# A change to a kernel

A Trainium2 kernel in Tile for eight cores. Each change is traced through the code before it is run; then its result is given, and at the end why.

## The inputs

From the reference program:

~~~python
kernel_name = 'mk_prb_d1_jaxref_r4_92c536'
~~~

The reference program's inputs, by name, type and shape, before any split over the cores:

~~~text
L0_attn_x: bfloat16 [4, 1024, 256]
L0_attn_W_qkv: bfloat16 [256, 768]
L0_attn_b_qkv: bfloat16 [768]
L0_attn_W_out: bfloat16 [256, 256]
L0_attn_b_out: bfloat16 [256]
L0_ffn_w_gate: bfloat16 [16, 256]
L0_ffn_w1_e: bfloat16 [16, 128, 256]
L0_ffn_w3_e: bfloat16 [16, 128, 256]
L0_ffn_w2_e: bfloat16 [16, 256, 128]
L0_ffn_w1_s: bfloat16 [256, 256]
L0_ffn_w3_s: bfloat16 [256, 256]
L0_ffn_w2_s: bfloat16 [256, 256]
~~~

## The kernel

This version passes the check below. Parts that the changes do not touch are left out, as marked.

~~~python
import contextlib
import numpy as np
import ml_dtypes
import concourse.bass as bass
import concourse.tile as tile
from concourse import mybir
AF = mybir.ActivationFunctionType
OP = mybir.AluOpType
BF = mybir.dt.bfloat16
F32 = mybir.dt.float32
I32 = mybir.dt.int32
AX = mybir.AxisListType
ET = mybir.EngineType
C0 = 54.0
BMAX = 128.0
MMAX = 10.0
# ... lines 17 to 19 left out
def _tables():
# ... lines 21 to 23 left out
    for gg in range(2):
        for j in range(4):
            for r in range(16):
                src = 16 * (4 * gg + j)
# ... lines 28 to 34 left out
    cf = np.zeros((128, 16), np.float32)
# ... lines 36 to 43 left out
    tb = np.zeros((128, 2, 1024), np.float32)
    for p in range(128):
        tb[p, 0] = cos[p % 8]
        tb[p, 1] = sin[p % 8]
    return cb.astype(bf), cf, tb.astype(bf)
def kernel(tc: tile.TileContext, ins: dict, outs: list) -> None:
# ... lines 50 to 61 left out
    with contextlib.ExitStack() as es:
        cp = es.enter_context(tc.sbuf_pool(name="const", bufs=1))
        wk = es.enter_context(tc.sbuf_pool(name="work", bufs=3))
        pp = es.enter_context(tc.psum_pool(name="ps", bufs=2))
        dp = es.enter_context(tc.tile_pool(name="dram", bufs=1, space=bass.MemoryType.DRAM))
        BUFS = {"s": 2, "g": 1, "u": 1, "a0": 1, "a1": 1}
        def ps(shape, dtype, tag, name):
            return pp.tile(shape, dtype, tag=tag, bufs=BUFS[tag], name=name)
        xt = cp.tile([128, 8, 256], BF, name="xt")
        cb = cp.tile([128, NCB], BF, name="cb")
        brow = cp.tile([6, 128], BF, name="brow")
        cf = cp.tile([128, 16], F32, name="cf")
        wn = cp.tile([128, 2, 768], BF, name="wn")
        tb = cp.tile([128, 2, 1024], BF, name="tb")
# ... lines 76 to 82 left out
        xrT = cp.tile([128, 2, 512], BF, name="xrT")
        tq = cp.tile([128, 2, 512], BF, name="tq")
        xo = cp.tile([128, 4, 256], BF, name="xo")
        ones = cp.tile([128, 128], BF, name="ones")
        warm = cp.tile([128, 1], F32, name="warm")
        epst = cp.tile([128, 1], F32, name="epst")
        zb = cp.tile([128, 512], BF, name="zb")
# ... lines 90 to 95 stand in the diff
                eng.dma_start(out=xt[:, 2 * b : 2 * b + 2, :], in_=x2[b * 256 : (b + 1) * 256, :].rearrange("(t p) c -> p t c", p=128))
            nc.gpsimd.dma_start(out=cb[:], in_=cb_d[:, :])
            nc.gpsimd.dma_start(out=brow[:], in_=bqkv[:].rearrange("(o n) -> o n", n=128))
# ... lines 99 to 111 stand in the diff
            nc.gpsimd.dma_start(out=xo[:], in_=x2[bass.ds(own, 512), :].rearrange("(t p) c -> p t c", p=128))
            nc.sync.dma_start_transpose(out=xrT[:], in_=x2[bass.ds(own, 512), :])
            nc.sync.dma_start_transpose(out=wgT[:], in_=wg[:, :])
            nc.sync.dma_start_transpose(out=w1T[:, :, 2048:2304], in_=w1s[:, :])
            nc.sync.dma_start_transpose(out=w3T[:, :, 2048:2304], in_=w3s[:, :])
            nc.sync.dma_start_transpose(out=w2T[:, 16:18, :], in_=w2s[:, :])
            def swap(c0, c1):
                nc.sync.dma_start(out=wx[0:64, :, c0:c1], in_=w1T[64:128, :, c0:c1])
                nc.sync.dma_start(out=wx[64:128, :, c0:c1], in_=w3T[0:64, :, c0:c1])
# ... lines 121 to 130 left out
                    swap(q * 512 - 512, q * 512)
            swap(1536, 2048)
        ident = cb[:, 0:128]
        bm8 = cb[:, 640:648]
        def sel(gg, s):
            return cb[:, 128 + gg * 256 + s * 128 : 256 + gg * 256 + s * 128]
# ... lines 137 to 265 stand in the diff
                for i in range(12):
                    nc.tensor.matmul(pn[:, i, hg * 8 : hg * 8 + 8], lhsT=sq[hg][:, i * 128 : (i + 1) * 128], rhs=bm8, start=True, stop=True)
# ... lines 268 to 305 stand in the diff
            M = wk.tile([128, 4, 128], F32, name="M", bufs=1)
            nc.vector.memset(M[:], 0.0)
            for g in range(4):
                for j in range(4):
                    rs = slice(64 * (j // 2), 64 * (j // 2) + 64)
                    for qt in range(4):
                        sp = ps([128, 2, 512], F32, "s", "sp")
                        for hf in range(2):
                            nc.tensor.matmul(sp[:, hf, :], lhsT=Qz[rs, g, j % 2, qt * 128 : (qt + 1) * 128], rhs=Kf[rs, g, hf * 512 : (hf + 1) * 512], start=True, stop=True)
                        nc.vector.tensor_reduce(out=M[:, qt, 32 * j + 16 : 32 * j + 17], in_=sp[:].rearrange("p a b -> p (a b)"), axis=AX.X, op=OP.max)
                MT = ps([128, 512], F32, "g", "MT")
                for qt in range(4):
                    nc.tensor.transpose(MT[:, qt * 128 : (qt + 1) * 128], M[:, qt, :], idf[:])
                for jj in range(2):
                    nc.vector.scalar_tensor_tensor(out=Qz[:, g, jj, :], in0=MT[:], scalar=cf[:, 2 + jj : 3 + jj], in1=Qz[:, g, jj, :], op0=OP.mult, op1=OP.add)
        cbc = [cp.tile([128, 4, 2, 16, 32], BF, name=f"cbc{c}") for c in range(2)]
        def gate():
            pg = ps([128, 128], F32, "u", "pg")
            for i in range(4):
                for k in range(2):
# ... lines 326 to 340 stand in the diff
            yield
            V.tensor_tensor(out=lg[:], in0=pgs[:, 0:4, :], in1=lg[:], op=OP.subtract)
            yield
            V.tensor_tensor(out=lg[:], in0=lg[:], in1=ro[:].unsqueeze(2).to_broadcast([128, 4, 16]), op=OP.mult)
            yield
            nc.scalar.activation(out=lg[:], in_=lg[:], func=AF.Tanh, scale=0.5)
            sc = cp.tile([128, 4, 4, 4], F32, name="sc")
            scf = sc[:].rearrange("p t g e -> p (t g e)")
            V.tensor_scalar(out=scf, in0=lg[:].rearrange("p t e -> p (t e)"), scalar1=0.5, scalar2=0.5, op0=OP.mult, op1=OP.add)
            yield
# ... lines 351 to 353 left out
            V.tensor_tensor(out=hi[:], in0=s2[:, :, :, 0], in1=s2[:, :, :, 1], op=OP.max)
            yield
            V.tensor_tensor(out=lo[:], in0=s2[:, :, :, 0], in1=s2[:, :, :, 1], op=OP.min)
            yield
            V.tensor_tensor(out=lo[:], in0=hi[:], in1=lo[:], op=OP.add)
            yield
# ... lines 360 to 362 left out
            V.tensor_tensor(out=gt1[:], in0=lo[:, :, 0], in1=lo[:, :, 1], op=OP.max)
            yield
            V.tensor_tensor(out=gsf, in0=hi[:, :, 0], in1=hi[:, :, 1], op=OP.add)
            yield
            V.tensor_tensor(out=gsf, in0=gsf, in1=gt1[:], op=OP.max)
            yield
            rk = cp.tile([128, 4, 4], F32, name="rk")
            cmp_ = cp.tile([128, 4, 4], F32, name="cmp_")
            V.memset(rk[:], 0.0)
            yield
            for a in range(4):
                ga = gs[:, :, a : a + 1]
                if a > 0:
                    V.tensor_tensor(out=cmp_[:, :, 0:a], in0=ga.to_broadcast([128, 4, a]), in1=gs[:, :, 0:a], op=OP.is_gt)
# ... lines 377 to 396 left out
            for i in range(4):
                V.max(out=m8[:, i, :], in_=mk[:, i, :])
                yield
            V.memset(m8[:, :, 4:8], 0.0)
            yield
            for i in range(4):
                V.match_replace(out=rep[:, i, :], in_to_replace=m8[:, i, :], in_values=mk[:, i, :], imm_value=-2.0)
                yield
            cw = cp.tile([128, 4, 16], F32, name="cw")
            V.scalar_tensor_tensor(out=cw[:], in0=rep[:], scalar=-2.0, in1=sc[:].rearrange("p t g e -> p t (g e)"), op0=OP.is_equal, op1=OP.mult)
            yield
            cw4 = cw[:].rearrange("p t (g e) -> p t g e", e=4)
            V.tensor_tensor(out=cw4, in0=cw4, in1=al[:].unsqueeze(3).to_broadcast([128, 4, 4, 4]), op=OP.mult)
            yield
            ws = cp.tile([128, 4], F32, name="ws")
            V.tensor_reduce(out=ws[:], in_=cw[:], axis=AX.X, op=OP.add)
            yield
            V.tensor_scalar(out=ws[:], in0=ws[:], scalar1=1e-6, scalar2=2.0, op0=OP.add, op1=OP.mult)
            yield
            V.reciprocal(out=ws[:], in_=ws[:])
            yield
            cwb = cp.tile([128, 4, 16], BF, name="cwb")
            V.tensor_tensor(out=cwb[:], in0=cw[:], in1=ws[:].unsqueeze(2).to_broadcast([128, 4, 16]), op=OP.mult)
            yield
            cT = cp.tile([128, 2, 32], BF, name="cT")
            V.transpose(out=cT[:].rearrange("p c k -> p (c k)"), in_=cwb[:].rearrange("p t e -> p (t e)"))
            yield
            cd = dp.tile([2, 128, 32], BF, name="cd")
            G.dma_start(out=cd[:].rearrange("c r k -> r c k"), in_=cT[:])
            for c in range(2):
                G.dma_start(
                    out=cbc[c][:].rearrange("p a t e k -> p (a t e k)"),
                    in_=cd[c].rearrange("r k -> (r k)").rearrange("(o n) -> o n", o=1).to_broadcast([128, 4096]),
                )
        gate_ops = gate()
        def adv(k):
            for _ in range(k):
# ... lines 434 to 447 stand in the diff
            for k in range(2):
                nc.vector.tensor_scalar(out=bvT[:, k, :], in0=ones[:], scalar1=bcol[:, 4 + k : 5 + k], scalar2=None, op0=OP.mult)
        def residual():
            pbo = ps([128, 256], F32, "u", "pbo")
            for k in range(2):
                nc.tensor.matmul(pbo[:], lhsT=bvT[:, k, :], rhs=wo[:, k, :], start=(k == 0), stop=False)
            nc.tensor.matmul(pbo[:], lhsT=ones[0:1, :], rhs=bor[0:1, :], start=False, stop=True)
            brd = cp.tile([128, 256], F32, name="brd")
            nc.scalar.copy(out=brd[:], in_=pbo[:])
            for i in range(4):
                nc.gpsimd.tensor_tensor(out=xres[:, i, :], in0=xo[:, i, :], in1=brd[:], op=OP.add)
        def gu_mm(gp, up, e, a, ts):
            for kk in range(4):
                for r, dst in ((0, gp), (1, up)):
                    src, w = (xoT, (w1T, w3T)[r]) if kk % 2 == r else (xs, wx)
                    rs = slice(64 * r, 64 * r + 64)
                    nc.tensor.matmul(dst[:, a, :], lhsT=w[rs, kk // 2, e * 128 : (e + 1) * 128], rhs=src[rs, kk // 2, ts], start=(kk == 0), stop=(kk == 3))
        def silu_u(gp, up, out_, shape, comb):
            uc = wk.tile(shape, BF, name="uc")
            if comb is None:
                nc.vector.tensor_scalar(out=uc[:], in0=up[:], scalar1=0.5, scalar2=None, op0=OP.mult)
            else:
                nc.vector.tensor_tensor(
                    out=uc[:].rearrange("p e (a k) -> p a e k", k=32), in0=up[:].rearrange("p e (a k) -> p a e k", k=32), in1=comb, op=OP.mult
                )
            t = wk.tile(shape, BF, name="t")
            nc.scalar.activation(out=t[:], in_=gp[:], func=AF.Tanh, scale=0.5)
            gc = wk.tile(shape, BF, name="gc")
            nc.vector.tensor_tensor(out=gc[:], in0=gp[:], in1=uc[:], op=OP.mult)
            nc.vector.scalar_tensor_tensor(out=out_, in0=t[:], scalar=1.0, in1=gc[:], op0=OP.add, op1=OP.mult)
        fresh = [True, True]
        ytile = [None]
        def y_mm(h, a, ts, e):
            for r in range(2):
                rs = slice(64 * r, 64 * r + 64)
                nc.tensor.matmul(acc[r][:, 0:256], lhsT=h[rs, a, ts], rhs=w2T[rs, e, :], start=fresh[r], stop=True, skip_group_check=True)
                fresh[r] = False
        hsh = [cp.tile([128, 2, 256], BF, name=f"hsh{c}") for c in range(2)]
        class Shared:
            def __init__(self, c):
                self.c = c
            def first(self):
                self.gp = ps([128, 2, 256], F32, "g", "gps")
                self.up = ps([128, 2, 256], F32, "u", "ups")
                gu_mm(self.gp, self.up, 16, 0, slice(self.c * 256, (self.c + 1) * 256))
            def second(self):
                gu_mm(self.gp, self.up, 17, 1, slice(self.c * 256, (self.c + 1) * 256))
# ... lines 495 to 498 left out
        class Group:
            def __init__(self, n):
                self.t, self.q = n // 4, n % 4
                self.ts = slice(self.t * 128, self.t * 128 + 128)
            def first(self):
                self.gp = ps([128, 4, 128], F32, "g", "gp")
                self.up = ps([128, 4, 128], F32, "u", "up")
                for a in range(2):
                    gu_mm(self.gp, self.up, 4 * self.q + a, a, self.ts)
            def second(self):
# ... lines 509 to 515 stand in the diff
                ytile[0] = self.t
                if self.q == 0:
                    for a in range(2):
                        y_mm(hsh[self.t // 2], a, slice((self.t % 2) * 128, (self.t % 2) * 128 + 128), 16 + a)
                for a in range(4):
                    y_mm(self.h, a, slice(0, 128), 4 * self.q + a)
# ... lines 522 to 524 left out
        on = [cp.tile([128, nq, 256], BF, name=f"on{c}") for c, (_, nq) in enumerate(chunks)]
        its = [(c, w, kt) for c, (_, nq) in enumerate(chunks) for w in range(2 * nq) for kt in range(8)]
        ptile = {}
        def scores(n):
            c, w, kt = its[n]
            q0, nq = chunks[c]
            ng = 2 // nq
            s = ps([128, 2, 512], F32, "s", "s")
            for i in range(ng):
                g = w * ng + i
                for r in range(2):
                    rs = slice(64 * r, 64 * r + 64)
                    nc.tensor.matmul(
                        s[:, r, i * 256 : i * 256 + 512 // ng], lhsT=Kf[rs, g, kt * 128 : (kt + 1) * 128],
# ... lines 539 to 546 stand in the diff
            c, w, kt = its[n]
            nq = chunks[c][1]
            p = ptile.pop(n)
            for b in range(8):
                if nq == 2:
                    head, slot = 4 * w + b // 2, b
                else:
                    slot = 4 * (b // 2 % 2) + 2 * (b // 4) + b % 2
                    head = 8 * w + slot
                o = 256 + slot * 17
                for r in range(2):
                    rs = slice(64 * r, 64 * r + 64)
                    nc.tensor.matmul(acc[r][:, o : o + 17], lhsT=p[rs, b * 128 : (b + 1) * 128], rhs=Va[rs, kt, head, :], start=fresh[r], stop=True, skip_group_check=True)
                    fresh[r] = False
            if kt == 7:
                last = n == 63
                pa = wk.tile([128, 392], F32, name="pa", bufs=2)
                lo = 0 if ytile[0] is not None and not last else 256
                nc.vector.tensor_copy(out=pa[:, lo:], in_=acc[0][:, lo:392])
                nc.vector.tensor_tensor(out=pa[:, lo:], in0=acc[1][:, lo:392], in1=pa[:, lo:], op=OP.add)
                po_ = pa[:, 256:392].rearrange("p (j q d) -> p j q d", j=8 // nq, q=nq)
                rl = wk.tile([128, 8 // nq, nq], F32, name="rl")
                nc.vector.reciprocal(out=rl[:], in_=po_[:, :, :, 16])
                wd = 128 // nq
                for q in range(nq):
                    nc.vector.tensor_tensor(
                        out=on[c][:, q, w * wd : (w + 1) * wd].rearrange("p (j d) -> p j d", d=16), in0=po_[:, :, q, 0:16],
                        in1=rl[:, :, q : q + 1].to_broadcast([128, 8 // nq, 16]), op=OP.mult,
                    )
                if ytile[0] is not None and not last:
                    yx = xres[:, ytile[0], :]
                    nc.gpsimd.tensor_tensor(out=yx, in0=pa[:, 0:256], in1=yx, op=OP.add)
                    ytile[0] = None
                fresh[:] = [True, True]
        oTs = [cp.tile([128, 2, nq, 128], BF, name=f"oT{c}") for c, (_, nq) in enumerate(chunks)]
        def out_t(c, ks, tag):
            nq = chunks[c][1]
            pt2 = ps([128, len(ks), nq, 128], BF, tag, "pt2")
            for i, k in enumerate(ks):
                for q in range(nq):
                    nc.tensor.transpose(pt2[:, i, q, :], on[c][:, q, k * 128 : (k + 1) * 128], ident)
            return pt2
        def out_c(c, ks, pt2):
            nc.vector.tensor_copy(out=oTs[c][:, ks[0] : ks[-1] + 1], in_=pt2[:])
        def out_mm(c, ks, po):
            for q in range(chunks[c][1]):
                for k in ks:
                    nc.tensor.matmul(po[:, q, :], lhsT=oTs[c][:, k, q, :], rhs=wo[:, k, :], start=(k == 0), stop=(k == 1))
        def out_add(c, po):
            q0, nq = chunks[c]
            nc.vector.tensor_tensor(out=mine[c][:], in0=po[:], in1=xres[:, q0 : q0 + nq, :], op=OP.add)
        def out_a(c):
            out_c(c, (0, 1), out_t(c, (0, 1), "u"))
        def out_b(c):
            po = ps([128, chunks[c][1], 256], F32, "u", "po")
            out_mm(c, (0, 1), po)
            out_add(c, po)
            send(c)
        def send(c):
            q0, nq = chunks[c]
            with tc.collective(replica_groups=[list(range(8))], shared_outs=[every[c][:]], sems=1) as cc:
                (recv,) = cc.sems
                inc = cc.remote_dma_broadcast_einops(every[c][:], mine[c][:].rearrange("p q f -> p (q f)"), remote_sem=recv, repeat="R p f -> S p R f")
                cc.wait_inc(recv, inc, acquire=[every[c][:]])
# ... lines 611 to 638 stand in the diff
            at.setdefault(start[m], []).append((gr.second, 1))
            at.setdefault(start[m], []).append((gr.act, 2))
            if ready[m] is not None:
                at.setdefault(ready[m], []).append((gr.third, 1))
# ... lines 643 to 680 stand in the diff
~~~

## The check

Each version is built for the chip and then run in the instruction-level simulator with its race detector on. The run must end, and the outputs must be finite and agree with the reference within bounds. A version can fail by a data race, a semaphore race, a deadlock, NaN or inf, wrong values, a read of memory that it has not written, or a refusal by the build. The simulator fills memory that was never written with NaN and refuses most reads of bytes that still belong to an earlier tile. Tile gives a tile its slot at its first write; tiles of one tag take their slots in the order in which the code first writes them, while other ready work may be reordered; a deadlock over slots is found when the kernel is built.

## Change 1, to the kernel above

~~~diff
--- before.py
+++ after.py
@@ -90,6 +90,23 @@
         w1f = w1e[:, :, :].rearrange("e f h -> (e f) h")
         w3f = w3e[:, :, :].rearrange("e f h -> (e f) h")
         w2f = w2e[:, :, :].rearrange("e h f -> (e h) f")
+        mv = cp.tile([128, 8, 2], F32, name="mv")
+        rstd = cp.tile([128, 8], F32, name="rstd")
+        nmr = cp.tile([128, 8], F32, name="nmr")
+        xn = cp.tile([128, 8, 256], BF, name="xn")
+        mhalf = cp.tile([128, 4], F32, name="mhalf")
+        def root(b):
+            sl = slice(4 * b, 4 * b + 4)
+            nc.vector.tensor_scalar(out=rstd[:, sl], in0=mv[:, sl, 1], scalar1=1e-5, scalar2=None, op0=OP.add)
+            nc.gpsimd.tensor_tensor(out=rstd[:, sl], in0=rstd[:, sl], in1=mhalf[:], op=OP.pow)
+        def norm(b, tiles):
+            sl = slice(4 * b, 4 * b + 4)
+            nc.vector.scalar_tensor_tensor(out=nmr[:, sl], in0=mv[:, sl, 0], scalar=-1.0, in1=rstd[:, sl], op0=OP.mult, op1=OP.mult)
+            for i in tiles:
+                nc.vector.tensor_scalar(
+                    out=xn[:, i, :], in0=xt[:, i, :], scalar1=rstd[:, i : i + 1], scalar2=nmr[:, i : i + 1],
+                    op0=OP.mult, op1=OP.add,
+                )
         with tc.manual_schedule(engines={ET.SP, ET.Activation, ET.Pool, ET.DVE}):
             for b in range(4):
                 eng = (nc.sync, nc.scalar)[b % 2]
@@ -99,13 +116,24 @@
             nc.scalar.dma_start(out=cf[:], in_=cf_d[:, :])
             nc.scalar.dma_start(out=wn[:], in_=wqkv[:, :].rearrange("(k p) n -> p k n", p=128))
             nc.scalar.dma_start(out=tb[:], in_=tb_d[:, :, :])
-            nc.vector.memset(epst[:], 1e-5)
+            nc.vector.memset(epst[:], 0.0)
+            nc.vector.memset(mhalf[:], -0.5)
             nc.vector.memset(zb[:], 0.0)
             nc.vector.memset(ones[:], 1.0)
-            nc.scalar.activation(out=warm[:], in_=epst[:], func=AF.Sqrt)
+            nc.scalar.activation(out=warm[:], in_=epst[:], func=AF.Tanh)
             pid = nc.partition_id()
             half = pid % 2
             own = half * 512
+            st = cp.tile([128, 8, 6], F32, name="st")
+            for i in range(8):
+                nc.vector.bn_stats(out=st[:, i, :], in_=xt[:, i, :])
+                if i > 0:
+                    nc.vector.bn_aggr(out=mv[:, i - 1, :], in_=st[:, i - 1, :])
+                if i == 4:
+                    root(0)
+                    norm(0, range(0, 4))
+            nc.vector.bn_aggr(out=mv[:, 7, :], in_=st[:, 7, :])
+            root(1)
             nc.gpsimd.dma_start(out=tq[:], in_=tb_d[:, :, bass.ds(own, 512)])
             nc.gpsimd.dma_start(out=wo[:], in_=wout[:, :].rearrange("(k p) n -> p k n", p=128))
             nc.gpsimd.dma_start(out=bor[:], in_=bout[:].rearrange("(o n) -> o n", o=1))
@@ -137,129 +165,65 @@
         acc = [ps([128, 512], F32, f"a{r}", f"acc{r}") for r in range(2)]
         for r in range(2):
             nc.tensor.matmul(acc[r][:], lhsT=zb[64 * r : 64 * r + 64, 0:128], rhs=zb[64 * r : 64 * r + 64, :], start=True, stop=True)
-        mv = cp.tile([128, 8, 2], F32, name="mv")
-        rstd = cp.tile([128, 8], F32, name="rstd")
-        nmr = cp.tile([128, 8], F32, name="nmr")
-        xn = cp.tile([128, 8, 256], BF, name="xn")
         xnT = cp.tile([128, 2, 1024], BF, name="xnT")
         bcol = cp.tile([128, 8], F32, name="bcol")
-        with tc.manual_schedule(engines={ET.PE, ET.Activation, ET.DVE}):
-            def warmup(k):
-                for i in range(k):
-                    nc.tensor.matmul(acc[i % 2][:], lhsT=zb[:, 0:128], rhs=zb[:], start=True, stop=True)
-            warmup(28)
-            pb = ps([128, 8], BF, "s", "pb")
-            nc.tensor.transpose(pb[:, 0:6], brow[:], ident[0:6, 0:6])
-            st = cp.tile([128, 8, 6], F32, name="st")
-            def stats(i):
-                nc.vector.bn_stats(out=st[:, i, :], in_=xt[:, i, :])
-            def aggr(i):
-                nc.vector.bn_aggr(out=mv[:, i, :], in_=st[:, i, :])
-            def root(b):
-                sl = slice(4 * b, 4 * b + 4)
-                nc.scalar.activation(out=rstd[:, sl], in_=mv[:, sl, 1], func=AF.Sqrt, bias=epst[:])
-            def norm(b):
-                sl = slice(4 * b, 4 * b + 4)
-                nc.vector.reciprocal(out=rstd[:, sl], in_=rstd[:, sl])
-                nc.vector.scalar_tensor_tensor(out=nmr[:, sl], in0=mv[:, sl, 0], scalar=-1.0, in1=rstd[:, sl], op0=OP.mult, op1=OP.mult)
-                for i in range(4 * b, 4 * b + 4):
-                    nc.vector.tensor_scalar(
-                        out=xn[:, i, :], in0=xt[:, i, :], scalar1=rstd[:, i : i + 1], scalar2=nmr[:, i : i + 1],
-                        op0=OP.mult, op1=OP.add,
-                    )
-            def tpose(b):
-                for k in range(2):
-                    pt = ps([128, 512], BF, "gu"[k], "pt")
-                    for i in range(4):
-                        nc.tensor.transpose(pt[:, i * 128 : (i + 1) * 128], xn[:, 4 * b + i, k * 128 : (k + 1) * 128], ident)
-                    if b == 1 and k == 0:
-                        nc.vector.tensor_copy(out=xnT[:, k, b * 512 : (b + 1) * 512], in_=pt[:])
-                    else:
-                        nc.scalar.copy(out=xnT[:, k, b * 512 : (b + 1) * 512], in_=pt[:])
-            for i in range(6):
-                stats(i)
-                if i > 0:
-                    aggr(i - 1)
-                if i == 4:
-                    root(0)
-            norm(0)
-            tpose(0)
-            warmup(4)
-            for i in range(6, 8):
-                stats(i)
-                aggr(i - 1)
-            aggr(7)
-            root(1)
-            nc.scalar.activation(out=warm[:], in_=rstd[:, 7:8], func=AF.Tanh)
-            norm(1)
-            nc.vector.tensor_copy(out=bcol[:, 0:6], in_=pb[:, 0:6])
-            tpose(1)
         xoT = cp.tile([128, 2, 512], BF, name="xoT")
-        nc.vector.tensor_copy(out=xoT[:], in_=xnT[:, :, bass.ds(own, 512)])
         xs = cp.tile([128, 2, 512], BF, name="xs")
-        nc.gpsimd.dma_start(out=xs[0:64], in_=xoT[64:128])
-        nc.gpsimd.dma_start(out=xs[64:128], in_=xoT[0:64])
+        def warmup(k):
+            for i in range(k):
+                nc.tensor.matmul(acc[i % 2][:], lhsT=zb[:, 0:128], rhs=zb[:], start=True, stop=True)
+        def tpose(b):
+            for k in range(2):
+                pt = ps([128, 512], BF, "gu"[k], "pt")
+                for i in range(4):
+                    nc.tensor.transpose(pt[:, i * 128 : (i + 1) * 128], xn[:, 4 * b + i, k * 128 : (k + 1) * 128], ident)
+                if b == 1 and k == 0:
+                    nc.vector.tensor_copy(out=xnT[:, k, b * 512 : (b + 1) * 512], in_=pt[:])
+                else:
+                    nc.scalar.copy(out=xnT[:, k, b * 512 : (b + 1) * 512], in_=pt[:])
         Qz = cp.tile([128, 4, 2, 512], BF, name="Qz")
         Kf = cp.tile([128, 4, 1024], BF, name="Kf")
         sq = [cp.tile([128, 1536], BF, name=f"sq{h}") for h in range(2)]
-        ksum = cp.tile([128, 4], F32, name="ksum")
+        ksum = cp.tile([128, 4, 2], F32, name="ksum")
         mq = cp.tile([16, 4], F32, name="mq")
-        krs, qrs = {}, {}
-        def prep_a(hg):
-            kqb = wk.tile([128, 1536], BF, name="kqb", bufs=2)
-            kb, qb = kqb[:, 512:1536], kqb[:, 0:512]
-            kr = wk.tile([128, 2, 1024], BF, name="kr", bufs=2)
-            pk = ps([128, 2, 512], F32, "s", "pk")
-            for hf in range(2):
-                for k in range(2):
-                    nc.tensor.matmul(pk[:, hf, :], lhsT=wn[:, k, 256 + hg * 128 : 384 + hg * 128], rhs=xnT[:, k, hf * 512 : (hf + 1) * 512], start=(k == 0), stop=(k == 1))
-            pq = ps([128, 512], F32, "gu"[hg], "pq")
+        kqb = [cp.tile([128, 1536], BF, name=f"kqb{h}") for h in range(2)]
+        kr = [cp.tile([128, 2, 1024], BF, name=f"kr{h}") for h in range(2)]
+        qr = [cp.tile([128, 2, 512], BF, name=f"qr{h}") for h in range(2)]
+        Qf = [cp.tile([128, 512], BF, name=f"Qf{g}") for g in range(4)]
+        def kproj(hg, hf, dst):
             for k in range(2):
-                nc.tensor.matmul(pq[:], lhsT=wn[:, k, hg * 128 : (hg + 1) * 128], rhs=xoT[:, k, :], start=(k == 0), stop=(k == 1))
-            step = 512 if hg == 0 else 1024
-            for c0 in range(0, 1024, step):
-                hs = slice(c0, c0 + step)
-                nc.scalar.activation(out=kb[:, hs], in_=pk[:].rearrange("p a b -> p (a b)")[:, hs], func=AF.Identity, bias=bcol[:, 2 + hg : 3 + hg])
-                nc.vector.tensor_tensor(out=kr[:, :, hs], in0=kb[:, hs].unsqueeze(1).to_broadcast([128, 2, step]), in1=tb[:, :, hs], op=OP.mult)
-            nc.scalar.activation(out=qb, in_=pq[:], func=AF.Identity, bias=bcol[:, hg : hg + 1])
-            adv(hg)
-            qr = wk.tile([128, 2, 512], BF, name="qr", bufs=2)
-            nc.vector.tensor_tensor(out=qr[:], in0=qb.unsqueeze(1).to_broadcast([128, 2, 512]), in1=tq[:], op=OP.mult)
-            krs[hg], qrs[hg] = kr, qr
-            def squares():
-                nc.gpsimd.tensor_tensor(out=sq[hg][:], in0=kqb[:], in1=kqb[:], op=OP.mult)
-            return squares
-        def prep_b(hg):
-            kr, qr = krs[hg], qrs[hg]
-            pks = [ps([128, 2, 512], F32, "s", "pk2") for gg in range(2)]
-            for hf in range(2):
-                hs = slice(hf * 512, (hf + 1) * 512)
-                for s in range(2):
-                    for gg in range(2):
-                        rs = slice(64 * gg, 64 * gg + 64)
-                        nc.tensor.matmul(pks[gg][:, hf, :], lhsT=sel(gg, s)[rs], rhs=kr[rs, s, hs], start=(s == 0), stop=(s == 1))
-            pqs = [ps([128, 512], F32, "gu"[gg], "pq2") for gg in range(2)]
+                nc.tensor.matmul(dst, lhsT=wn[:, k, 256 + hg * 128 : 384 + hg * 128], rhs=xnT[:, k, hf * 512 : (hf + 1) * 512], start=(k == 0), stop=(k == 1))
+        def qproj(hg, dst):
+            for k in range(2):
+                nc.tensor.matmul(dst, lhsT=wn[:, k, hg * 128 : (hg + 1) * 128], rhs=xoT[:, k, :], start=(k == 0), stop=(k == 1))
+        def kbias(hg, hf, src):
+            nc.scalar.activation(out=kqb[hg][:, 512 + hf * 512 : 1024 + hf * 512], in_=src, func=AF.Identity, bias=bcol[:, 2 + hg : 3 + hg])
+        def qbias(hg, cs, src):
+            nc.scalar.activation(out=kqb[hg][:, cs], in_=src[:, cs], func=AF.Identity, bias=bcol[:, hg : hg + 1])
+        def krope(hg, hf):
+            hs = slice(hf * 512, hf * 512 + 512)
+            nc.vector.tensor_tensor(out=kr[hg][:, :, hs], in0=kqb[hg][:, 512 + hf * 512 : 1024 + hf * 512].unsqueeze(1).to_broadcast([128, 2, 512]), in1=tb[:, :, hs], op=OP.mult)
+        def qrope(hg, cs):
+            nc.vector.tensor_tensor(out=qr[hg][:, :, cs], in0=kqb[hg][:, cs].unsqueeze(1).to_broadcast([128, 2, cs.stop - cs.start]), in1=tq[:, :, cs], op=OP.mult)
+        def ksel(hg, hf, dsts):
             for s in range(2):
                 for gg in range(2):
                     rs = slice(64 * gg, 64 * gg + 64)
-                    nc.tensor.matmul(pqs[gg][:], lhsT=sel(gg, s)[rs], rhs=qr[rs, s, :], start=(s == 0), stop=(s == 1))
-            for gg in range(2):
-                g = 2 * hg + gg
-                nc.scalar.activation(out=Kf[:, g, :], in_=pks[gg][:].rearrange("p a b -> p (a b)"), func=AF.Identity, bias=cf[:, 5:6], accum_out=ksum[:, g : g + 1])
-                Qf = wk.tile([128, 512], BF, name="Qf", bufs=2)
-                if gg == 0:
-                    nc.vector.tensor_scalar(out=Qf[:], in0=pqs[gg][:], scalar1=cf[:, 4:5], scalar2=None, op0=OP.add)
-                else:
-                    nc.scalar.activation(out=Qf[:], in_=pqs[gg][:], func=AF.Identity, bias=cf[:, 4:5])
-                if gg == 0:
-                    adv(3)
-                if g == 3:
-                    return lambda jj: mask(g, jj, Qf)
-                for jj in range(2):
-                    mask(g, jj, Qf)
-                    adv(3)
-        def mask(g, jj, Qf):
-            nc.vector.tensor_scalar(out=Qz[:, g, jj, :], in0=Qf[:], scalar1=cf[:, jj : jj + 1], scalar2=None, op0=OP.mult)
+                    nc.tensor.matmul(dsts[gg], lhsT=sel(gg, s)[rs], rhs=kr[hg][rs, s, hf * 512 : hf * 512 + 512], start=(s == 0), stop=(s == 1))
+        def qsel(hg, cs, dsts):
+            for s in range(2):
+                for gg in range(2):
+                    rs = slice(64 * gg, 64 * gg + 64)
+                    nc.tensor.matmul(dsts[gg][:, cs], lhsT=sel(gg, s)[rs], rhs=qr[hg][rs, s, cs], start=(s == 0), stop=(s == 1))
+        def kfin(g, hf, src):
+            nc.scalar.activation(out=Kf[:, g, hf * 512 : hf * 512 + 512], in_=src, func=AF.Identity, bias=cf[:, 5:6], accum_out=ksum[:, g, hf : hf + 1])
+        def qfin(g, cs, src):
+            nc.vector.tensor_scalar(out=Qf[g][:, cs], in0=src[:, cs], scalar1=cf[:, 4:5], scalar2=None, op0=OP.add)
+        def mask(g, cs):
+            for jj in range(2):
+                nc.vector.tensor_scalar(out=Qz[:, g, jj, cs], in0=Qf[g][:, cs], scalar1=cf[:, jj : jj + 1], scalar2=None, op0=OP.mult)
+        def squares(hg):
+            nc.gpsimd.tensor_tensor(out=sq[hg][:], in0=kqb[hg][:], in1=kqb[hg][:], op=OP.mult)
         def guard_a():
             pn = ps([128, 12, 16], F32, "g", "pn")
             for hg in range(2):
@@ -268,38 +232,30 @@
             mx = cp.tile([128, 2, 16], BF, name="mx")
             nc.vector.tensor_reduce(out=mx[:, 0, :], in_=pn[:, 0:4, :].rearrange("p t h -> p h t"), axis=AX.X, op=OP.max)
             nc.vector.tensor_reduce(out=mx[:, 1, :], in_=pn[:, 4:12, :].rearrange("p t h -> p h t"), axis=AX.X, op=OP.max)
-            adv(3)
-            pnt = ps([16, 2, 128], BF, "u", "pnt")
-            for s in range(2):
-                nc.tensor.transpose(pnt[:, s, :], mx[:, s, :], ident)
-            nc.vector.tensor_reduce(out=mq[:, 0:2], in_=pnt[:], axis=AX.X, op=OP.max)
-        def guard_b(last_mask):
             ks2 = cp.tile([128, 4], BF, name="ks2")
             kss = cp.tile([128, 4], F32, name="kss")
-            nc.vector.tensor_scalar(out=kss[:], in0=ksum[:], scalar1=BMAX / MMAX / 1024.0, scalar2=None, op0=OP.mult)
-            adv(1)
+            nc.vector.tensor_tensor(out=kss[:], in0=ksum[:, :, 0], in1=ksum[:, :, 1], op=OP.add)
+            nc.vector.tensor_scalar(out=kss[:], in0=kss[:], scalar1=BMAX / MMAX / 1024.0, scalar2=None, op0=OP.mult)
             nc.vector.tensor_tensor(out=ks2[:], in0=kss[:], in1=kss[:], op=OP.mult)
-            pkb = ps([16, 8], F32, "s", "pkb")
+            return mx, ks2
+        def guard_b(mx, ks2):
+            pnt = ps([16, 512], BF, "u", "pnt")
+            for s in range(2):
+                nc.tensor.transpose(pnt[:, s * 128 : s * 128 + 128], mx[:, s, :], ident)
+            pkb = ps([16, 8], F32, "g", "pkb")
             for g in range(4):
                 nc.tensor.matmul(pkb[:, 0:1], lhsT=cb[:, 648 + g * 16 : 664 + g * 16], rhs=ks2[:, g : g + 1], start=(g == 0), stop=(g == 3))
-            last_mask(0)
+            nc.vector.tensor_reduce(out=mq[:, 0:2], in_=pnt[:, 0:256].rearrange("p (s n) -> p s n", s=2), axis=AX.X, op=OP.max)
             nc.vector.tensor_tensor(out=mq[:, 2:3], in0=mq[:, 1:2], in1=pkb[:, 0:1], op=OP.max)
-            adv(1)
             nc.vector.tensor_tensor(out=mq[:, 3:4], in0=mq[:, 0:1], in1=mq[:, 2:3], op=OP.mult)
-            adv(1)
             fl = cp.tile([16, 1], BF, name="fl")
             nc.vector.tensor_scalar(out=fl[:], in0=mq[:, 3:4], scalar1=(4.0 * BMAX) ** 2, scalar2=None, op0=OP.is_lt)
-            vproj(range(2, 4))
-            pf = ps([1, 8], F32, "s", "pf")
+            return fl
+        fi = cp.tile([1, 1], I32, name="fi")
+        def guard_c(fl):
+            pf = ps([1, 8], F32, "u", "pf")
             nc.tensor.matmul(pf[:, 0:1], lhsT=fl[:], rhs=ones[0:16, 0:1], start=True, stop=True)
-            last_mask(1)
-            fi = cp.tile([1, 1], I32, name="fi")
             nc.vector.tensor_copy(out=fi[:], in_=pf[:, 0:1])
-            return fi
-        def fallback(fi):
-            good = nc.values_load(fi[0:1, 0:1], engines=[ET.PE, ET.DVE], min_val=0, max_val=16)
-            with tc.If(good < 16, preferred_fallthrough_block=False):
-                true_max()
         def true_max():
             idf = wk.tile([128, 128], F32, name="idf", bufs=1)
             nc.vector.tensor_copy(out=idf[:], in_=ident)
@@ -326,15 +282,16 @@
                     nc.tensor.matmul(pg[:, i * 16 : (i + 1) * 16], lhsT=xrT[:, k, i * 128 : (i + 1) * 128], rhs=wgT[:, k, :], start=(k == 0), stop=(k == 1))
             for k in range(2):
                 nc.tensor.matmul(pg[:, 64:80], lhsT=ones[:], rhs=wgT[:, k, :], start=(k == 0), stop=(k == 1))
+            yield
             V, G = nc.vector, nc.gpsimd
+            pgs = cp.tile([128, 5, 16], F32, name="pgs")
+            V.tensor_copy(out=pgs[:], in_=pg[:, 0:80].rearrange("p (t e) -> p t e", e=16))
+            yield
             mo = cp.tile([128, 4, 2], F32, name="mo")
             nc.vector.tensor_copy(out=mo[:], in_=mv[:, bass.ds(half * 4, 4), :])
             yield
             ro = cp.tile([128, 4], F32, name="ro")
             nc.vector.tensor_copy(out=ro[:], in_=rstd[:, bass.ds(half * 4, 4)])
-            yield
-            pgs = cp.tile([128, 5, 16], F32, name="pgs")
-            V.tensor_copy(out=pgs[:], in_=pg[:, 0:80].rearrange("p (t e) -> p t e", e=16))
             yield
             lg = cp.tile([128, 4, 16], F32, name="lg")
             V.tensor_tensor(out=lg[:], in0=pgs[:, 4:5, :].to_broadcast([128, 4, 16]), in1=mo[:, :, 0:1].to_broadcast([128, 4, 16]), op=OP.mult)
@@ -434,14 +391,12 @@
                 next(gate_ops, None)
         Va = cp.tile([128, 8, 16, 17], BF, name="Va")
         nc.gpsimd.memset(Va[:, :, :, 16:17], 1.0)
-        def vproj(tiles):
-            for i in tiles:
-                pv_ = ps([128, 256], F32, "gu"[i % 2], "pv_")
+        def vproj(i, tag):
+            pv_ = ps([128, 2, 256], F32, tag, "pv_")
+            for a in range(2):
                 for k in range(2):
-                    nc.tensor.matmul(pv_[:], lhsT=xnT[:, k, i * 128 : (i + 1) * 128], rhs=wn[:, k, 512:768], start=(k == 0), stop=(k == 1))
-                dst = Va[:, i, :, 0:16]
-                src = pv_[:].rearrange("p (h d) -> p h d", d=16)
-                nc.scalar.copy(out=dst, in_=src)
+                    nc.tensor.matmul(pv_[:, a, :], lhsT=xnT[:, k, (i + a) * 128 : (i + a + 1) * 128], rhs=wn[:, k, 512:768], start=(k == 0), stop=(k == 1))
+            nc.vector.tensor_copy(out=Va[:, i : i + 2, :, 0:16], in_=pv_[:].rearrange("p a (h d) -> p a h d", d=16))
         xres = cp.tile([128, 4, 256], F32, name="xres")
         bvT = cp.tile([128, 2, 128], BF, name="bvT")
         def bvt():
@@ -509,7 +464,7 @@
                 for a in range(2, 4):
                     gu_mm(self.gp, self.up, 4 * self.q + a, a, self.ts)
             def act(self):
-                self.h = wk.tile([128, 4, 128], BF, name="h", bufs=5)
+                self.h = wk.tile([128, 4, 128], BF, name="h", bufs=8)
                 silu_u(self.gp, self.up, self.h[:], [128, 4, 128], cbc[self.t // 2][:, :, self.t % 2, 4 * self.q : 4 * self.q + 4, :])
             def third(self):
                 assert ytile[0] in (None, self.t)
@@ -539,8 +494,8 @@
                         rhs=Qz[rs, g, :, q0 * 128 : (q0 + nq) * 128], start=True, stop=True,
                     )
             return s
-        def exps(n, s):
-            p = wk.tile([128, 1024], BF, name="p", bufs=6)
+        def exps(n, s, p=None):
+            p = wk.tile([128, 1024], BF, name="p", bufs=6) if p is None else p
             nc.scalar.activation(out=p[:], in_=s[:].rearrange("p a b -> p (a b)"), func=AF.Exp, scale=0.25)
             ptile[n] = p
         def pvs(n):
@@ -611,28 +566,48 @@
             ov = out[:, :, :].rearrange("b t f -> (b t) f").rearrange("(r q p) f -> p r q f", r=8, q=4)
             for q in range(nq):
                 nc.sync.dma_start(out=ov[:, :, q0 + q, :], in_=every[c][:, :, q * 256 : (q + 1) * 256])
-        with tc.manual_schedule(engines={ET.PE, ET.DVE}):
-            sq0 = prep_a(0)
-            adv(3)
-            sq0()
-            sq1 = prep_a(1)
+        C0s, C1s, ALL = slice(0, 256), slice(256, 512), slice(0, 512)
+        with tc.manual_schedule(engines={ET.PE, ET.Activation, ET.DVE}):
+            warmup(10)
+            pb = ps([128, 8], BF, "s", "pb")
+            nc.tensor.transpose(pb[:, 0:6], brow[:], ident[0:6, 0:6])
+            tpose(0)
+            warmup(3)
+            pk = ps([128, 2, 512], F32, "s", "pk")
+            kproj(0, 0, pk[:, 0, :])
+            nc.vector.tensor_copy(out=bcol[:, 0:6], in_=pb[:, 0:6])
+            norm(1, range(4, 8))
+            kbias(0, 0, pk[:, 0, :])
+            warmup(2)
+            tpose(1)
+            krope(0, 0)
+            nc.vector.tensor_copy(out=xoT[:], in_=xnT[:, :, bass.ds(own, 512)])
+            kproj(0, 1, pk[:, 1, :])
+            kbias(0, 1, pk[:, 1, :])
+            pq = ps([128, 512], F32, "g", "pq")
+            qproj(0, pq[:])
+            qbias(0, C0s, pq)
+            krope(0, 1)
+            qrope(0, C0s)
+            qbias(0, C1s, pq)
+            nc.gpsimd.dma_start(out=xs[0:64], in_=xoT[64:128])
+            nc.gpsimd.dma_start(out=xs[64:128], in_=xoT[0:64])
+            squares(0)
             adv(2)
-            sq1()
-            bvt()
-            warmup(2)
-            prep_b(0)
-            warmup(2)
-            last_mask = prep_b(1)
-            guard_a()
-            vproj(range(0, 2))
-            fi = guard_b(last_mask)
-            vproj(range(4, 8))
-            residual()
-            adv(100)
-        fallback(fi)
+            pk0 = ps([128, 2, 512], F32, "s", "pk0")
+            for hf in range(2):
+                ksel(0, hf, [pk0[:, hf, :], acc[hf][:]])
+            kfin(0, 0, pk0[:, 0, :])
+            pqs = [ps([128, 512], F32, "gu"[gg], "pqs") for gg in range(2)]
+            qsel(0, C0s, pqs)
+            kfin(0, 1, pk0[:, 1, :])
+            qfin(0, C0s, pqs[0])
+            mask(0, C0s)
+            qrope(0, C1s)
+            qsel(0, C1s, pqs)
         groups = [Shared(0), Shared(1)] + [Group(n) for n in range(16)]
-        start = [1 + int(m * 3.25) + (m >= 13) for m in range(18)]
-        ready = [None, None, 13, 15, 19, 22, 26, 28, 31, 35, 42, 43, 45, 50, 58, 59, 60, 62]
+        start = [10 + int(m * 2.8) for m in range(18)]
+        ready = [None, None, 18, 21, 23, 27, 34, 35, 36, 38, 42, 44, 46, 50, 58, 59, 60, 61]
         at = {}
         for m, gr in enumerate(groups):
             at.setdefault(start[m], []).append((gr.first, 1))
@@ -643,38 +618,117 @@
             if m in (3, 9, 13):
                 f = lambda c={3: 0, 9: 1, 13: 2}[m], gr=gr: nc.gpsimd.tensor_copy(out=every[c][:, 0, 0:4], in_=gr.h[:, 0, 0:4])
                 at[ready[m]].append((f, 1))
-        at.setdefault(43, []).append((lambda: out_a(0), 3))
-        at.setdefault(46, []).append((lambda: out_b(0), 3))
-        at.setdefault(53, []).append((lambda: out_a(1), 3))
-        at.setdefault(59, []).append((lambda: out_b(1), 3))
+        def later(n, f, ph=3):
+            at.setdefault(n, []).append((f, ph))
+        later(42, lambda: out_a(0))
+        later(45, lambda: out_b(0))
+        later(51, lambda: out_a(1))
+        later(59, lambda: out_b(1))
+        def q_rest():
+            qfin(0, C1s, pqs[0])
+            qfin(1, ALL, pqs[1])
+            adv(2)
+            mask(0, C1s)
+            mask(1, ALL)
+            adv(2)
+        def k1_in():
+            for hf in range(2):
+                kfin(1, hf, acc[hf][:])
+        def v_in(i):
+            vproj(i, "g")
+            vproj(i + 2, "u")
+            adv(2)
+        def k_in():
+            for hf in range(2):
+                t = ps([128, 512], F32, "gu"[hf], "pk")
+                kproj(1, hf, t[:])
+                kbias(1, hf, t[:])
+                adv(2)
+                krope(1, hf)
+        def q_in():
+            t = ps([128, 512], F32, "g", "pq")
+            qproj(1, t[:])
+            qbias(1, ALL, t)
+            adv(4)
+            qrope(1, ALL)
+            squares(1)
+        def k_sel(hf):
+            ts = [ps([128, 512], F32, "gu"[gg], "pks") for gg in range(2)]
+            ksel(1, hf, [t[:] for t in ts])
+            for gg in range(2):
+                kfin(2 + gg, hf, ts[gg][:])
+            adv(5)
+        def q_sel():
+            ts = [ps([128, 512], F32, "gu"[gg], "pqs") for gg in range(2)]
+            qsel(1, ALL, ts)
+            for gg in range(2):
+                qfin(2 + gg, ALL, ts[gg])
+                adv(2)
+            for gg in range(2):
+                mask(2 + gg, ALL)
+                adv(2)
+        later(0, k1_in, 1)
+        later(0, q_rest)
+        later(0, lambda: v_in(0))
+        later(1, lambda: v_in(4))
+        later(2, k_in)
+        later(3, q_in)
+        later(4, lambda: k_sel(0))
+        later(5, lambda: k_sel(1))
+        later(6, q_sel)
+        later(7, lambda: (bvt(), residual(), adv(100)))
+        gd = []
+        later(8, lambda: gd.append(guard_a()))
+        later(9, lambda: gd.append(guard_b(*gd[0])))
+        later(9, lambda: guard_c(gd[1]))
+        def step(n, sn):
+            fs = at.get(n, [])
+            end, late = n > 0 and n % 8 == 0, n % 8 == 1
+            if end:
+                if n == 64:
+                    out_c(2, (0,), out_t(2, (0,), "g"))
+                    po2.append(ps([128, 1, 256], F32, "u", "po"))
+                    out_mm(2, (0,), po2[0])
+                pvs(n - 1)
+            if n + 1 < 64 and sn is None:
+                sn = scores(n + 1)
+            for ph in range(4):
+                for f, k in fs:
+                    if k == ph:
+                        f()
+                if ph == 0 and n >= 1 and not late and not end:
+                    pvs(n - 1)
+                if ph == 1 and n + 1 < 64:
+                    exps(n + 1, sn)
+            if late and n >= 1:
+                pvs(n - 1)
+        def fallback(w):
+            keep = dict(ptile)
+            assert sorted(keep) == [w - 2, w - 1]
+            good = nc.values_load(fi[0:1, 0:1], engines=[ET.PE, ET.Activation, ET.DVE], min_val=0, max_val=16)
+            with tc.If(good < 16, preferred_fallthrough_block=False):
+                true_max()
+                fresh[:] = [True, True]
+                for n in range(w):
+                    exps(n, scores(n), keep.get(n))
+                    if n not in keep:
+                        pvs(n)
+            ptile.update(keep)
+        W = 15
+        po2 = []
+        with tc.manual_schedule(engines={ET.PE, ET.Activation, ET.DVE}):
+            exps(0, scores(0))
+            for n in range(W):
+                step(n, None)
+        fallback(W + 1)
         with tc.manual_schedule(engines={ET.PE, ET.Activation}):
-            exps(0, scores(0))
-            for n in range(65):
-                fs = at.get(n, [])
-                end, late = n > 0 and n % 8 == 0, n % 8 == 1
-                if end:
-                    if n == 64:
-                        out_c(2, (0,), out_t(2, (0,), "g"))
-                        po2 = ps([128, 1, 256], F32, "u", "po")
-                        out_mm(2, (0,), po2)
-                    pvs(n - 1)
-                if n + 1 < 64:
-                    sn = scores(n + 1)
-                for ph in range(4):
-                    for f, k in fs:
-                        if k == ph:
-                            f()
-                    if ph == 0 and n >= 1 and not late and not end:
-                        pvs(n - 1)
-                    if ph == 1 and n + 1 < 64:
-                        exps(n + 1, sn)
-                if late and n >= 1:
-                    pvs(n - 1)
+            for n in range(W, 65):
+                step(n, None)
             pt2 = out_t(2, (1,), "g")
             yx = xres[:, 3, :]
             nc.vector.tensor_tensor(out=yx, in0=acc[0][:, 0:256], in1=yx, op=OP.add)
             out_c(2, (1,), pt2)
             nc.vector.tensor_tensor(out=yx, in0=acc[1][:, 0:256], in1=yx, op=OP.add)
-            out_mm(2, (1,), po2)
-            out_add(2, po2)
+            out_mm(2, (1,), po2[0])
+            out_add(2, po2[0])
             send(2)
~~~

### Trace

1. Hunks in order.
 - Hunk 1: `mv`, `rstd`, `nmr`, `xn` move up. New `mhalf` [128,4] F32. `root` becomes a DVE add plus a Pool `pow`; `norm` loses its reciprocal.
 - Hunk 2: `epst` is 0.0, the warm activation is Tanh, and the statistics enter the first manual block (SP, Activation, Pool, DVE).
 - Hunk 3: preparation is split into `kproj`, `qproj`, `kbias`, `krope`, `ksel`, `kfin`, `mask` and others. `kqb`, `kr`, `qr`, `Qf` become constants; `ksum` becomes [128,4,2].
 - Hunk 4: the guard splits into a, b, c (tags "g", "u").
 - Hunk 5: the gate yields after its matmuls and copies `pgs` first.
 - Hunk 6: `vproj` does two tiles per bank. Then `h` gets 8 buffers and `exps` may take a given `p`.
 - Last hunks: preparation is spread over steps 0 to 9, `fallback` comes after step 14, and `start`/`ready` are new.

2. Statistics. Iteration 4 aggregates tile 3, then `root(0)` reads `mv[:, 0:4, 1]`, all written. `bn_aggr(out=mv[:, 7, :]` precedes `root(1)`. The result is (var+1e-5)^-0.5, already inverse, so dropping the reciprocal is consistent; the gate's `ro` also wants the inverse. `mhalf` is filled by `memset(mhalf[:], -0.5)` before its first read. The Pool operands are SBUF, so the PSUM prohibition is not met. Whether Pool takes `OP.pow` in a tensor-tensor form the Trainium skill does not say; that stays a residual build risk. `epst` at zero: its printed use as a sqrt bias is gone.

3. Could the first block stall? Pool's order is the `cb` and `brow` loads, two pows, then `tq`, `wo`. The pows wait for DVE, which waits for `xt` loads issued on SP and Activation earlier. `norm(0, ...)` waits for the first pow. No wait points back.

4. PSUM slots. "s" holds 2×2 banks, "g", "u", "a0", "a1" one each: 8. Sequence on "s": `pb`, `pk`, `pk0`, `scores(0)`, `scores(1)`. `pb` ends at the `bcol` copy, before `pk0`; `pk` ends at `kbias(0, 1, ...)`, before `scores(0)`; `pk0` ends at `kfin(0, 1, ...)`, before `scores(1)`. "g": two `pt`, `pq`, `pqs[0]`, `vproj`. "u": two `pt`, `pg`, `pqs[1]`, `vproj`. `adv(2)` runs the gate's matmuls and the `pgs` copy, so `pg` is finished before `pqs`. `pqs` is finished in `q_rest`, ahead of `v_in(0)` in the same phase list. Every predecessor's last access precedes its successor's first write in program order.

5. In-order engines in the second block. ACT: `pt` copies, `kbias(0,0)`, `pt` copy for b=1, `kbias(0,1)`, `qbias`, `kfin`. `kbias` needs `bcol`, which DVE copies before `norm(1)`. DVE's `krope(0,0)` follows the b=1 copy and needs only `kbias(0,0)`. PE's `ksel(0, 1)` needs `krope(0,1)`, which needs only preceding work. No cycle.

6. Bits and row tiles. `ksel` sends gg=0 to `pk0[:, hf, :]` and gg=1 to `acc[hf][:]`, so the two row halves use different banks. Interleaving s and gg leaves one open group per bank. `qsel` on C1s clears the bits of a bank whose C0 group is finished; the skill's PSUM page says `first_mm` clears bits, not data, so the C0 values stay for `qfin`. The same covers the two groups in `pv_`, 2×256 fp32 = one bank.

7. Is `acc` overwritten before `kfin(1, ...)` reads it? `k1_in` runs in step 0, phase 1. The first `pvs(0)` is at the end of step 1 (`late`), with `fresh` True, so its first matmul starts anew. Tile tracks that write after read.

8. Inputs of the early scores. Chunk sizes are in lines left out; 64 iterations and the `nq == 2` branch imply widths 2,1,1. Then n=0..7 use g=0 and Qz columns 0:256, written by `mask(0, C0s)`. n=8, issued in step 7, needs g=1, done in step 0. n=16, issued in step 15, needs g=2: Kf from steps 4 and 5, masks from step 6. `Va` tiles 0..3 come in step 0 and 4..7 in step 1; `pvs(0)` follows both. `pvs(4)` in step 5 is safe.

9. Guard. `sq[1]` is written in step 3 after all three parts of `kqb[1]`; both halves of `ksum` for g=2,3 by step 5. `guard_a` at step 8 thus reads complete data. `kss` adds the halves, then scales, equal to the former whole sum. At step 9 `pnt` ("u") and `pkb` ("g") follow `pn`; `pf` ("u") comes after the reduce of `pnt`. The combined `mq` instruction has one PSUM input.

10. Fallback position. After step 14, `pvs(13)` has run and `exps(15)` too, so `ptile` holds 14 and 15; `fallback(16)` asserts `[w - 2, w - 1]` = [14, 15]. It replays n=0..15 on corrected Qz, with `fresh` reset, and pvs for 0..13. `pvs(7)` renormalises `on[0]` for w=0; 8..13 rebuild acc. Both branches leave `fresh` False. `values_load` covers PE, Activation, DVE; `pvs` reaches Pool only if `ytile[0]` is set, and the earliest `third` is step 18.

11. Could the two kept `p` tiles deadlock the replay? `p` has 6 slots, 14 and 15 hold two, and slots come from a free pool, leaving four. Each replayed `p` ends at its own `pvs` before the next is written. `exps(14)` and `exps(15)` write the kept tiles. This closes.

12. Live "g", "u" tiles at the If: `Shared(1)` starts and acts at step 12, `Group(0)` at 15. None is live, so `MT` gets "g".

13. Expert schedule. Starts: 10, 12, 15, 18, ..., 57. t=0 thirds at 18, 21, 23, 27, flushed at 24 and 32; t=1 at 34, 35, 36, 38, flushed at 40; t=2 at 42, 44, 46, 50, flushed at 48 and 56; t=3 at 58..61, taken at the end. The assertion on `ytile` holds. `out_b(0)` at 45 and `out_b(1)` at 59 follow their flushes. Live `h` never exceeds 8. `cbc` is produced by `adv(100)` at step 7, before the act at 15.

14. Space. `Qf` grows 2 KiB and `h` 3 KiB; the other former work tiles had two buffers of the same size. The total cannot be formed, since `every` and `mine` are left out. The limit remains a possible but unshown fault.

15. Weighing. No certain fault was met. The riskiest new access is the replay over kept `p` tiles and live `acc`, closed by `if n not in keep:` and the `fresh` reset. Pool `pow` and about 5 KiB of SBUF growth are the remaining doubts, both pointing at a build refusal. The forecast is a pass.

Verdict before the run: it passes the check (chance of passing: 75 in 100).

### Result

The version passed the check.

## Why change 1 passed

A near version deadlocked:

~~~text
concourse.bass_interp.DeadlockException: Deadlock detected!
Tile pv__377 (needed by I-378, InstMatmult from kernel.py::398) is waiting for a slot of tag 'g' of pool 'ps' (bufs=1); all of that tag's slots are held by pqs_347.
If the tiles on a line above must be live at the same time, raise bufs= for their tag or give some of them another tag.
Core 0, ins I-379, InstMatmult from kernel.py::398 deadlocked waiting for instruction I-378, InstMatmult from kernel.py::398 to start in instruction I-379
Core 0, ins I-380, InstMatmult from kernel.py::398 deadlocked waiting for instruction I-379, InstMatmult from kernel.py::398 to start in instruction I-380
[cut]
~~~

From that version to this one:

~~~diff
--- before.py
+++ after.py
@@ -669,6 +669,6 @@
                 adv(2)
         later(0, k1_in, 1)
+        later(0, q_rest)
         later(0, lambda: v_in(0))
-        later(1, q_rest, 0)
         later(1, lambda: v_in(4))
         later(2, k_in)
~~~

The place that the near version tests is the one-slot tag "g" in step 0. `pqs[0]` takes that slot and is last read by `qfin(0, C1s, pqs[0])` in `q_rest`. The next "g" tile is the `pv_` that `v_in(0)` makes through `vproj(i, "g")`. In this version `later(0, q_rest)` stands before `later(0, lambda: v_in(0))`. Both are phase 3 of step 0 and the list keeps their order, so the last read of `pqs[0]` is issued before the matmul that needs its slot.

The near version had `later(1, q_rest, 0)`, so `v_in(0)` came a step earlier than that read. Its message says tile `pv__377`, needed by I-378, waits for tag 'g' (bufs=1), whose slots are held by `pqs_347`.

The deciding rule, from the code and the message, is that for a one-slot tag the old tile's last read must not stand, in the fixed order of its engine, behind work that waits for the new tile's first write. PE, Activation and DVE are all in `manual_schedule`. The printed lines of the message name only matmul waits; by the near version's code order the rest of the cycle is DVE, where `vproj`'s `tensor_copy` waits for the matmul while `qfin` stands behind that copy. `pqs[1]` and `vproj(i + 2, "u")` have the same order on "u"; that wait is not in the printed message.

The trace in hindsight. The forecast was right. Step 4 decided it: it saw that `pqs` is "finished in `q_rest`, ahead of `v_in(0)` in the same phase list", which is exactly the order the near version lacked. Recounted: `ptile` holds 14 and 15 at `fallback(16)`, starts run from 10 to 57, and the SBUF growth is 2 KiB for `Qf` plus 3 KiB for `h`. Step 8's chunk widths rest on left-out lines, inferred from 64 iterations (32+16+16). The pass settles step 2's doubt over Pool `pow` and step 14's over space, for the build and the simulator only; `pow` on a chip is not run.

To carry over. When work under a manual schedule is spread over loop steps, check for each one-buffer PSUM tag that the last read of the old tile is issued before the next tile's first write, including the order of callbacks within one phase.
